# A change to a kernel

A Trainium2 kernel in Tile for eight cores. Each change is traced through the code before it is run; then its result is given, and at the end why.

## The inputs

From the reference program:

~~~python
kernel_name = 'mk_macaron_d1_jaxref_r8_190ac3'
~~~

The reference program's inputs, by name, type and shape, before any split over the cores:

~~~text
L0_attn_queries: bfloat16 [16, 256, 128]
L0_attn_keys: bfloat16 [1, 512, 128]
L0_attn_values: bfloat16 [1, 512, 128]
L0_attn_Wq_w: bfloat16 [128, 128]
L0_attn_Wq_b: bfloat16 [128]
L0_attn_Wk_w: bfloat16 [128, 128]
L0_attn_Wk_b: bfloat16 [128]
L0_attn_Wv_w: bfloat16 [128, 128]
L0_attn_Wv_b: bfloat16 [128]
L0_ffn_ln_scale: bfloat16 [128]
L0_ffn_ln_bias: bfloat16 [128]
L0_ffn_gate_w: bfloat16 [8, 128]
L0_ffn_Wg: bfloat16 [8, 128, 256]
L0_ffn_Wu: bfloat16 [8, 128, 256]
L0_ffn_Wd: bfloat16 [8, 256, 128]
L0_ffn_sWg: bfloat16 [128, 256]
L0_ffn_sWu: bfloat16 [128, 256]
L0_ffn_sWd: bfloat16 [256, 128]
~~~

## The kernel

This version passes the check below. Lines that stand in the diff are not repeated here, as marked.

~~~python
import contextlib
import numpy as np
import ml_dtypes
import concourse.bass as bass
from concourse import mybir
F32 = mybir.dt.float32
BF16 = mybir.dt.bfloat16
ACT = mybir.ActivationFunctionType
OP = mybir.AluOpType
AX = mybir.AxisListType
ENG = mybir.EngineType
EPS = 1e-5
KSHIFT = 0.58
NE = 8
def input_shard_spec():
    return {"L0_attn_queries": (("core_a", "core_b", "hbm"), None, None)}
def _table_f32():
    p = np.arange(128)
    m = (p // 8) % 4
    t = np.zeros((128, 48), np.float32)
    for k in range(128):
        h = k // 8
        if m[k] % 2 == 1:
            t[k, h - 1] = 1.0 / 8
        else:
            t[k, 16 + h + 1] = 1.0 / 8
    for i in range(4):
        t[:, 32 + i] = (m == i) * 8.0 ** -0.5
    t[:, 36] = m % 2 == 0
    t[:, 37] = m % 2 == 1
    t[:, 38:42] = -0.5
    return t
def kernel(tc, ins, outs):
    nc = tc.nc
    V, S, P, T = nc.vector, nc.scalar, nc.gpsimd, nc.tensor
    out = outs[0]
    x_d = ins["L0_attn_queries"]
    a_ = lambda n: ins["L0_attn_" + n]
    f_ = lambda n: ins["L0_ffn_" + n]
    with contextlib.ExitStack() as outer:
        cp = outer.enter_context(tc.sbuf_pool(name="const", bufs=1))
        inner = contextlib.ExitStack()
# ... lines 43 to 52 stand in the diff
            return ap.tile([128, 512], F32, name="acc", tag="acc")
        S.preload_act_table_set("natural_log_exp_and_others")
        x = cp.tile([128, 2, 2, 128], BF16, name="x")
        tab = cp.tile([128, 48], F32, name="tab")
        ident = cp.tile([128, 128], BF16, name="ident")
        tabd = nc.inline_tensor(_table_f32(), name="ktab")
        idd = nc.inline_tensor(np.eye(128).astype(ml_dtypes.bfloat16), name="kid")
        g8 = cp.tile([8, 128], BF16, name="g8")
        sc8 = cp.tile([8, 128], BF16, name="sc8")
        bi8 = cp.tile([8, 128], BF16, name="bi8")
        bcol = cp.tile([128, 2], BF16, name="bcol")
        bvr = cp.tile([1, 128], BF16, name="bvr")
        swg = cp.tile([128, 256], BF16, name="swg")
        swu = cp.tile([128, 256], BF16, name="swu")
        swd = cp.tile([128, 2, 128], BF16, name="swd")
        kv = cp.tile([128, 2, 4, 128], BF16, name="kv")
        wqkv = cp.tile([128, 3, 128], BF16, name="wqkv")
        xr = x_d.rearrange("b (p j) c -> b p (j c)", j=2)
        r1 = lambda a: a.rearrange("(o h) -> o h", o=1)
# ... lines 72 to 85 stand in the diff
            lst, key, shape = {"g": (wg, "Wg", [128, 2, 256]), "u": (wu, "Wu", [128, 2, 256]), "d": (wd, "Wd", [128, 2, 2, 128])}[kind]
            t = cp.tile(shape, BF16, name=f"w{kind}{e0}")
            pat = "e (p c) h -> p e c h" if kind == "d" else "e h i -> h e i"
            ld(t[:], f_(key)[e0:e0 + 2].rearrange(pat, c=2) if kind == "d" else f_(key)[e0:e0 + 2].rearrange(pat))
# ... lines 90 to 121 stand in the diff
            for t in range(nt):
                V.bn_stats(st[:, t], src[:, t])
            for t in range(nt):
                V.bn_aggr(mv[:, t], st[:, t])
            return mv
        def prsqrt(var, nt, nm):
            a = wp.tile([128, nt], F32, name=nm + "a")
            r = wp.tile([128, nt], F32, name=nm + "r")
            V.tensor_scalar(a[:], var, EPS, None, OP.add)
            P.tensor_tensor(r[:], a[:], tab[:, 38:38 + nt], OP.pow)
            return r
        def normalize(src, mv, r, nt, nm):
            xf = wp.tile([128, nt, 128], BF16, name=nm + "xf")
            for t in range(nt):
                V.tensor_scalar(xf[:, t], src[:, t], mv[:, t, 0:1], r[:, t:t + 1], OP.subtract, OP.mult)
            return xf
        def transp(src, n, o, eng=None):
            ps = pss(BF16)
# ... lines 140 to 182 stand in the diff
                T.matmul(ps2[:, t * 128:(t + 1) * 128], w[:, t].rearrange("p a b -> p (a b)"), ident[:],
# ... lines 184 to 202 stand in the diff
            def mm(self, ps, u, kind):
                n, first = self.n, True
                for k, e in enumerate(u):
                    wv = self.w(e)[kind][:, :].rearrange("p (i c) -> p c i", c=2)
                    src = self.xfT if (e < 0 or kind == 0) else self.xs[e][:]
                    for c in range(2):
# ... lines 209 to 236 stand in the diff
                    V.tensor_tensor(h[:, 0:m], s[:, 0:m], pu[:, 0:m], OP.mult)
                else:
                    V.scalar_tensor_tensor(h[:, 0:m], s[:, 0:m], sc, pu[:, 0:m], OP.mult, OP.mult)
                self.h[i] = h
            def down(self):
                i = self.nd
                self.nd += 1
                u, h, n = self.units[i], self.h[i], self.n
                for k, e in enumerate(u):
                    D = self.w(e)[2]
                    for c in range(2):
                        for j in range(n // 128):
                            o = (2 * k + c) * n + j * 128
# ... lines 250 to 277 stand in the diff
            gsum = cp.tile([8, 2], F32, name="gsum")
# ... lines 279 to 290 stand in the diff
            V.tensor_copy(ghl[:].rearrange("p a b -> p (a b)"), gp[:, 0:16])
# ... lines 292 to 327 stand in the diff
            kT = wp.tile([128, 512], F32, name="kT")
            kmax = cp.tile([128, 1], F32, name="kmax")
            kof = cp.tile([128, 4], F32, name="kof")
# ... lines 331 to 357 stand in the diff
            okt = wp.tile([128, 64], BF16, name="okt")
            qT = [cp.tile([128, 256], BF16, name=f"qT{b}") for b in range(2)]
            xfT1 = [wp.tile([128, 256], BF16, name=f"xfT1{b}") for b in range(2)]
            xfT2 = [cp.tile([128, 256], BF16, name=f"xfT2{b}") for b in range(2)]
            def pre_attn(b):
                xv = x1[:, 2 * b:2 * b + 2]
                F[b].result(xv, x[:, b])
                mv = stats(xv, 2, f"l1{b}")
                r = prsqrt(mv[:, :, 1], 2, f"l1{b}")
                xf = normalize(xv, mv, r, 2, f"l1{b}")
                rr = wp.tile([128, 2, 2], F32, name=f"rr{b}")
                V.tensor_scalar(rr[:, :, 0], r[:], 1.0, None, OP.add)
                V.scalar_tensor_tensor(rr[:, :, 1], r[:], -1.0, mv[:, :, 0], OP.mult, OP.mult)
                for t in range(2):
                    P.tensor_scalar(x1s[:, 2 * b + t], xv[:, t], rr[:, t, 0:1], rr[:, t, 1:2], OP.mult, OP.add)
                yield
                transp(xf, 2, xfT1[b][:])
                yield
                qps = pss()
                T.matmul(qps[:, 0:256], wqkvT[:, 0:128], xfT1[b][:], start=True, stop=True)
                V.tensor_scalar(qT[b][:].rearrange("p (s j) -> p j s", j=2), qps[:, 0:256].rearrange("p (j s) -> p j s", j=2),
                                bqk[:, 0:1], 0.0, OP.add, OP.max)
                yield
# ... lines 381 to 411 stand in the diff
                V.tensor_copy(ab[:, 0:2 * n], acc[:, 0:2 * n])
                yield
                sps = pss()
                for j in range(nj):
                    T.matmul(sps[:, j * 16:(j + 1) * 16], ab[:, j * 128:(j + 1) * 128], tab[:, 0:16], start=(j == 0), stop=False, skip_group_check=True)
                    T.matmul(sps[:, j * 16:(j + 1) * 16], ab[:, n + j * 128:n + (j + 1) * 128], tab[:, 16:32], start=False, stop=True, skip_group_check=True)
                rs = rp.tile([128, 32], F32, name="rs", tag="rs", bufs=2)
                rb = rp.tile([128, 2, 16, 8], BF16, name="rb", tag="rb", bufs=2)
                V.reciprocal(rs[:, 0:nj * 16], sps[:, 0:nj * 16])
                V.tensor_copy(rb[:, 0:nj], rs[:, 0:nj * 16].rearrange("p (a b) -> p a b", a=nj).unsqueeze(3).to_broadcast([128, nj, 16, 8]))
                n1 = rp.tile([128, 256], F32, name="n1", tag="n1", bufs=2)
                P.tensor_scalar(n1[:, 0:n], ab[:, n:2 * n], tab[:, 37:38], 0.0, OP.mult, OP.add)
                V.scalar_tensor_tensor(n1[:, 0:n], ab[:, 0:n], tab[:, 36:37], n1[:, 0:n], OP.mult, OP.add)
                yield
                rps = pss()
                for j in range(nj):
                    T.matmul(rps[:, j * 128:(j + 1) * 128], rb[:, j].rearrange("p a b -> p (a b)"), ident[:], start=(j == 0), stop=True, skip_group_check=True)
                V.tensor_tensor(n1[:, 0:n], n1[:, 0:n], rps[:, 0:n], OP.mult)
                xv = x2[:, 2 * b + j0:2 * b + j0 + nj]
                V.tensor_tensor(xv, n1[:, 0:n].rearrange("p (j c) -> p j c", c=128), x1s[:, 2 * b + j0:2 * b + j0 + nj], OP.add)
                mv = stats(xv, nj, nm + "l")
                r = prsqrt(mv[:, :, 1], nj, nm + "l")
                xf = normalize(xv, mv, r, nj, nm + "l")
                vv = wp.tile([128, 2, nj], F32, name=nm + "vv")
                V.tensor_tensor(vv[:, 0], r[:], r[:], OP.mult)
                V.tensor_tensor(vv[:, 1], vv[:, 0], mv[:, :, 1], OP.mult)
                rt = prsqrt(vv[:, 1], nj, nm + "t")
                if check:
                    cl = rp.tile([128, 32], F32, name="cl", tag="cl", bufs=2)
                    V.tensor_scalar(cl[:, 0:nj * 16], rs[:, 0:nj * 16], 1e-30, 1e30, OP.max, OP.min)
                    o = (2 * b + j0) * 16
                    V.tensor_tensor(okt[:, o:o + nj * 16], cl[:, 0:nj * 16], rs[:, 0:nj * 16], OP.is_equal)
                yield
# ... lines 445 to 473 stand in the diff
                T.matmul(vps[:, t * 128:(t + 1) * 128], ones[0:1, :], bvr[:], start=False, stop=True, skip_group_check=True)
            for m in range(4):
                o1 = 8 * (m ^ 1)
                P.memset(va[:, :, :, m, o1:o1 + 8], 1.0)
                V.tensor_scalar(va[:, :, :, m, 8 * m:8 * m + 8],
                                vps[:].rearrange("p (t g m d) -> p t g m d", t=4, g=4, m=4)[:, :, :, m, :], 0.0, None, OP.max)
            pieces = [Attn(0, 0, 256), Attn(1, 0, 128), Attn(1, 128, 128)]
# ... lines 481 to 539 stand in the diff
            F2[1].gate()
# ... lines 541 to 564 stand in the diff
            F2[2].down()
            F2[2].result(y[2][:], xres[2])
            fl = pss()
            T.matmul(fl[0:1, 0:64], ones[:, 0:1], okt[:], start=True, stop=True)
            flag = cp.tile([1, 1], mybir.dt.int32, name="flag")
            V.tensor_reduce(flag[:], fl[0:1, 0:64], AX.X, OP.min)
        inner.close()
        good = nc.values_load(flag[0:1, 0:1], min_val=0, max_val=128)
        with tc.If(good < 128, preferred_fallthrough_block=False):
            wp, rp, pp, sp, ap = open_pools("f")
            for b in range(2):
                acc = new_acc()
                first = True
                for h in range(16):
                    g, m = divmod(h, 4)
# ... lines 580 to 594 stand in the diff
                            T.matmul(acc[32 * g:32 * g + 32, o:o + 128], va[:, t, g, m], pT[:, t * 128:(t + 1) * 128],
                                     start=(m == 0 and j == 0 and t == 0), stop=(m >= 2 and t == 3), skip_group_check=True,
                                     tile_position=(0, 32 * g))
                R = Ffn(xfT2[b][:], 256, None)
# ... lines 599 to 607 stand in the diff
                else:
                    for i in (1, 2):
                        V.scalar_tensor_tensor(y[i][:, 0], R.acc[:, (i - 1) * 128:i * 128], 0.5, xres[i][:, 0], OP.mult, OP.add)
            inner.close()
        ov = out.rearrange("(r b) (p j) c -> b p r (j c)", b=2, j=2)
        with tc.collective(replica_groups=[list(range(8))], shared_outs=[e[:] for e in every], sems=3) as cc:
            for b in range(3):
                cc.remote_dma_broadcast_einops(every[b][:], y[b][:].rearrange("p t c -> p (t c)"), remote_sem=cc.sems[b], repeat="R p f -> S p R f")
            for b in range(3):
                cc.wait_inc(cc.sems[b], 16, acquire=[every[b][:]])
        nc.sync.dma_start(ov[0], every[0][:])
        nc.sync.dma_start(ov[1][:, :, 0:128], every[1][:])
        nc.sync.dma_start(ov[1][:, :, 128:256], every[2][:])
~~~

## The check

Each version is built for the chip and then run in the instruction-level simulator with its race detector on. The run must end, and the outputs must be finite and agree with the reference within bounds. A version can fail by a data race, a semaphore race, a deadlock, NaN or inf, wrong values, a read of memory that it has not written, or a refusal by the build. The simulator fills memory that was never written with NaN and refuses most reads of bytes that still belong to an earlier tile. Tile gives a tile its slot at its first write; tiles of one tag take their slots in the order in which the code first writes them, while other ready work may be reordered; a deadlock over slots is found when the kernel is built. The race detector takes semaphore waits and drains, with what follows from them, as order. Queue order serves between TensorE's matmuls and transposes, except in the row-tile case below; on another engine it does not order a compute instruction's write after an earlier compute instruction's read, whatever the distance. It also counts as data races, when nothing orders them, two engines on one PSUM bank and 32-partition quadrant, reads included; two matmuls from different row tiles of one tiling mode into one bank and quadrant; and two Pool instructions in which different Q7 cores both read or both write the same 16 partitions, the cores being counted from each operand's start partition. A wait on an engine's compute instruction covers its earlier compute instructions. Most reads of SBUF or PSUM bytes last written under another tensor's name are refused, padding included.

## Change 1, to the kernel above

~~~diff
--- before.py
+++ after.py
@@ -43,10 +43,10 @@
         def open_pools(tag):
             e = inner.enter_context
             return (e(tc.sbuf_pool(name="work" + tag, bufs=1)), e(tc.sbuf_pool(name="rot" + tag, bufs=4)),
-                    e(tc.psum_pool(name="ps" + tag, bufs=4)), e(tc.psum_pool(name="sm" + tag, bufs=2)), e(tc.psum_pool(name="acc" + tag, bufs=2)))
+                    e(tc.psum_pool(name="ps" + tag, bufs=2)), e(tc.psum_pool(name="sm" + tag, bufs=2)), e(tc.psum_pool(name="acc" + tag, bufs=2)))
         wp, rp, pp, sp, ap = open_pools("")
         def psw(dtype=F32):
-            return pp.tile([128, 512], dtype, name="pw", tag="pw")
+            return pp.tile([128, 1024], dtype, name="pw", tag="pw")
         def pss(dtype=F32):
             return sp.tile([128, 512], dtype, name="psm", tag="psm")
         def new_acc():
@@ -72,14 +72,19 @@
         ld = nc.sync.dma_start
         ld(x[:, 0].rearrange("p j c -> p (j c)"), xr[0])
         S.dma_start(ident[:], idd[:])
+        ld(x[:, 1].rearrange("p j c -> p (j c)"), xr[1])
         S.dma_start(g8[:], f_("gate_w")[:, :])
-        P.dma_start(sc8[:], r1(f_("ln_scale")).to_broadcast([8, 128]))
-        P.dma_start(bi8[:], r1(f_("ln_bias")).to_broadcast([8, 128]))
+        ld(sc8[:], r1(f_("ln_scale")).to_broadcast([8, 128]))
+        ld(wqkv[:, 1], a_("Wk_w")[:, :])
+        ld(bi8[:], r1(f_("ln_bias")).to_broadcast([8, 128]))
+        ld(kv[:, 0], a_("keys")[0].rearrange("(p t) c -> p t c", t=4))
         ld(swg[:], f_("sWg")[:, :])
-        ld(x[:, 1].rearrange("p j c -> p (j c)"), xr[1])
+        P.dma_start(bcol[:, 1:2], a_("Wk_b").rearrange("(p o) -> p o", o=1))
+        P.dma_start(wqkv[:, 0], a_("Wq_w")[:, :])
+        P.dma_start(wqkv[:, 2], a_("Wv_w")[:, :])
+        P.dma_start(kv[:, 1], a_("values")[0].rearrange("(p t) c -> p t c", t=4))
         P.dma_start(tab[:], tabd[:])
         P.dma_start(bcol[:, 0:1], a_("Wq_b").rearrange("(p o) -> p o", o=1))
-        P.dma_start(bcol[:, 1:2], a_("Wk_b").rearrange("(p o) -> p o", o=1))
         P.dma_start(bvr[:], r1(a_("Wv_b")))
         wg, wu, wd = [None] * NE, [None] * NE, [None] * NE
         def load_w(kind, e0):
@@ -90,32 +95,27 @@
             for k in range(2):
                 lst[e0 + k] = t[:, k]
         load_w("g", 0)
+        load_w("g", 2)
         ld(swu[:], f_("sWu")[:, :])
-        load_w("g", 2)
-        ld(wqkv[:, 1], a_("Wk_w")[:, :])
-        ld(kv[:, 0], a_("keys")[0].rearrange("(p t) c -> p t c", t=4))
+        load_w("g", 4)
         load_w("u", 0)
-        load_w("g", 4)
+        load_w("g", 6)
         ld(swd[:], f_("sWd").rearrange("(p c) h -> p c h", c=2))
+        load_w("u", 2)
         load_w("d", 0)
-        load_w("g", 6)
-        load_w("u", 2)
+        load_w("u", 4)
         load_w("d", 2)
-        load_w("u", 4)
+        load_w("u", 6)
         load_w("d", 4)
-        load_w("u", 6)
         load_w("d", 6)
-        ld(wqkv[:, 0], a_("Wq_w")[:, :])
-        ld(wqkv[:, 2], a_("Wv_w")[:, :])
-        ld(kv[:, 1], a_("values")[0].rearrange("(p t) c -> p t c", t=4))
-        wrep = [[cp.tile([128, 2, 4, 32], BF16, name=f"wrep{i}{b}") for b in range(2)] for i in range(2)]
+        wrep0 = cp.tile([128, 4, 4, 32], BF16, name="wrep0")
+        wrep1 = [cp.tile([128, 2, 4, 32], BF16, name=f"wrep1{b}") for b in range(2)]
         va = cp.tile([128, 4, 4, 4, 32], BF16, name="va")
         ones = cp.tile([128, 128], BF16, name="ones")
         ones8 = cp.tile([8, 128], F32, name="ones8")
         V.memset(ones[:], 1.0)
         V.memset(ones8[:], 1.0)
-        for b in range(2):
-            V.memset(wrep[0][b][:].bitcast(F32), 0.0)
+        V.memset(wrep0[:].bitcast(F32), 0.0)
         def stats(src, nt, nm):
             st = wp.tile([128, nt, 6], F32, name=nm + "st")
             mv = wp.tile([128, nt, 2], F32, name=nm + "mv")
@@ -140,43 +140,46 @@
             for t in range(n):
                 T.transpose(ps[:, t * 128:(t + 1) * 128], src[:, t], ident[:])
             (eng or V.tensor_copy)(o, ps[:, 0:n * 128])
-        def route_a(srcT, r, nt, nm):
+        def logits(parts, r, nt, nm):
             ps = pss()
             for t in range(nt):
+                srcT, o = parts[t]
                 for k in range(2):
-                    T.matmul(ps[:, t * 8:t * 8 + 8], srcT[:, t * 128:(t + 1) * 128], ghl[:, k],
+                    T.matmul(ps[:, t * 8:t * 8 + 8], srcT[:, o:o + 128], ghl[:, k],
                              start=(t == 0 and k == 0), stop=(k == 1), skip_group_check=True)
             B3 = [128, nt, 8]
             l = wp.tile(B3, F32, name=nm + "l")
             d = wp.tile(B3, F32, name=nm + "d")
+            k = wp.tile(B3, F32, name=nm + "k")
             m8 = wp.tile(B3, F32, name=nm + "m8")
             for t in range(nt):
                 V.scalar_tensor_tensor(l[:, t], ps[:, t * 8:t * 8 + 8], r[:, t:t + 1], cst[:], OP.mult, OP.add)
             for t in range(nt):
                 V.max(m8[:, t], l[:, t])
-            for t in range(nt):
-                V.tensor_scalar(d[:, t], l[:, t], m8[:, t, 0:1], None, OP.subtract)
-            return l, d, m8
-        def route_b(lds, w, nt, nm):
-            l, d, m8 = lds
+            V.tensor_tensor(d[:], l[:], m8[:, :, 0:1].to_broadcast(B3), OP.subtract)
+            V.tensor_tensor(k[:], l[:], m8[:, :, 1:2].to_broadcast(B3), OP.is_ge)
+            return d, k
+        def top2(dk, w, nt, nm, use_exp):
+            d, k = dk
             B3 = [128, nt, 8]
             e = wp.tile(B3, F32, name=nm + "e")
-            q = wp.tile(B3, F32, name=nm + "q")
             v = wp.tile(B3, F32, name=nm + "v")
-            th = wp.tile(B3, F32, name=nm + "th")
             den = wp.tile([128, nt], F32, name=nm + "den")
-            S.activation(th[:], d[:], ACT.Tanh, scale=0.5)
-            V.tensor_scalar(v[:], th[:], -1.0, 1.0, OP.mult, OP.add)
-            V.reciprocal(v[:], v[:])
-            V.scalar_tensor_tensor(e[:], th[:], 1.0, v[:], OP.add, OP.mult)
-            for t in range(nt):
-                V.scalar_tensor_tensor(q[:, t], l[:, t], m8[:, t, 1:2], e[:, t], OP.is_ge, OP.mult)
-            V.scalar_tensor_tensor(v[:], e[:], EPS, q[:], OP.mult, OP.add)
+            if use_exp:
+                S.activation(e[:], d[:], ACT.Exp)
+            else:
+                th = wp.tile(B3, F32, name=nm + "th")
+                S.activation(th[:], d[:], ACT.Tanh, scale=0.5)
+                V.tensor_scalar(v[:], th[:], -1.0, 1.0, OP.mult, OP.add)
+                V.reciprocal(v[:], v[:])
+                V.scalar_tensor_tensor(e[:], th[:], 1.0, v[:], OP.add, OP.mult)
+            V.tensor_tensor(k[:], k[:], e[:], OP.mult)
+            V.scalar_tensor_tensor(v[:], e[:], EPS, k[:], OP.mult, OP.add)
             V.tensor_reduce(den[:], v[:], AX.X, OP.add)
             V.reciprocal(den[:], den[:])
-            V.tensor_tensor(w[:, :, :, 0:8], q[:].unsqueeze(2).to_broadcast([128, nt, 4, 8]),
+            V.tensor_tensor(w[:, :, :, 0:8], k[:].unsqueeze(2).to_broadcast([128, nt, 4, 8]),
                             den[:].unsqueeze(2).unsqueeze(3).to_broadcast([128, nt, 4, 8]), OP.mult)
-        def route_c(w, xfT, nt, nm):
+        def weight_rows(w, nt, nm):
             n = nt * 128
             ps2 = pss()
             for t in range(nt):
@@ -184,19 +187,32 @@
                          start=(t == 0), stop=True, skip_group_check=True)
             wT = wp.tile([128, n], BF16, name=nm + "wT")
             V.tensor_copy(wT[:], ps2[:, 0:n])
-            xs = []
+            return wT
+        def expert_inputs(wT, xfTs, nm, on_dve=()):
+            n = wT.shape[1]
+            m = n // len(xfTs)
+            res = [[] for _ in xfTs]
+            bcs = []
             for e in range(NE):
-                bc = rp.tile([128, n], BF16, name="wbc", tag="wbc")
-                xe = wp.tile([128, n], BF16, name=f"{nm}xe{e}")
+                bc = rp.tile([128, n], BF16, name="wbc", tag=f"wbc{n}", bufs=8 if n == 512 else 12)
                 V.stream_shuffle(bc[:].bitcast(F32), wT[:].bitcast(F32), [e] * 32)
-                P.tensor_tensor(xe[:], xfT, bc[:], OP.mult)
-                xs.append(xe)
-            return xs
+                bcs.append(bc)
+                if on_dve:
+                    xe = wp.tile([128, m], BF16, name=f"{nm}xe0{e}")
+                    (V if e in on_dve else P).tensor_tensor(xe[:], xfTs[0], bc[:, 0:m], OP.mult)
+                    res[0].append(xe)
+            for i in range(1 if on_dve else 0, len(xfTs)):
+                for e in range(NE):
+                    xe = wp.tile([128, m], BF16, name=f"{nm}xe{i}{e}")
+                    P.tensor_tensor(xe[:], xfTs[i], bcs[e][:, i * m:(i + 1) * m], OP.mult)
+                    res[i].append(xe)
+            return res
         class Ffn:
             def __init__(self, xfT, n, acc):
                 self.xfT, self.n, self.acc = xfT, n, acc
                 self.s, self.h, self.xs, self.first = {}, {}, None, True
                 self.units = [[-1]] + [[e] for e in range(NE)] if n == 256 else [[-1], [0, 1], [2, 3], [4, 5], [6, 7]]
+                self.groups = [[0]] + [[i, i + 1] for i in range(1, len(self.units), 2)]
                 self.ng, self.nu, self.nd = 0, 0, 0
             def w(self, e):
                 return (swg, swu, swd) if e < 0 else (wg[e], wu[e], wd[e])
@@ -209,28 +225,30 @@
                         o = (2 * k + c) * n
                         T.matmul(ps[:, o:o + n], wv[:, c], src, start=first, stop=True, skip_group_check=True)
                         first = False
+                return len(u) * 2 * n
             def gate(self, tanh=False):
-                i = self.ng
+                us = self.groups[self.ng]
                 self.ng += 1
-                u = self.units[i]
-                m = len(u) * 2 * self.n
                 pg = psw()
-                self.mm(pg, u, 0)
-                s = rp.tile([128, 512], BF16, name="silu", tag="silu", bufs=24)
+                m = 0
+                for z, i in enumerate(us):
+                    m = z * 512 + self.mm(pg[:, z * 512:(z + 1) * 512], self.units[i], 0)
+                s = rp.tile([128, 1024], BF16, name="silu", tag="silu", bufs=12)
                 if tanh:
-                    th = rp.tile([128, 512], BF16, name="th", tag="th", bufs=3)
+                    th = rp.tile([128, 1024], BF16, name="th", tag="th", bufs=3)
                     S.activation(th[:, 0:m], pg[:, 0:m], ACT.Tanh, scale=0.5)
-                    V.scalar_tensor_tensor(s[:, 0:m], th[:, 0:m], 1.0, pg[:, 0:m], OP.add, OP.mult)
+                    for z in range(len(us)):
+                        c = slice(z * 512, min(m, z * 512 + 512))
+                        V.scalar_tensor_tensor(s[:, c], th[:, c], 1.0, pg[:, c], OP.add, OP.mult)
                 else:
                     S.activation(s[:, 0:m], pg[:, 0:m], ACT.Silu)
-                self.s[i] = (s, 0.5 if tanh else None)
-            def up(self, pool=None):
+                for z, i in enumerate(us):
+                    self.s[i] = (s[:, z * 512:(z + 1) * 512], 0.5 if tanh else None)
+            def up(self):
                 i = self.nu
                 self.nu += 1
-                u = self.units[i]
-                m = len(u) * 2 * self.n
-                pu = (pool or pss)()
-                self.mm(pu, u, 1)
+                pu = pss()
+                m = self.mm(pu, self.units[i], 1)
                 h = rp.tile([128, 512], BF16, name="h", tag="h", bufs=8)
                 s, sc = self.s[i]
                 if sc is None:
@@ -250,28 +268,30 @@
                             T.matmul(self.acc[:, j * 128:(j + 1) * 128], h[:, o:o + 128], D[:, c],
                                      start=self.first, stop=(e == NE - 1 and c == 1), skip_group_check=True)
                             self.first = False
-            def ud(self, pool=None):
-                self.up(pool)
+            def ud(self):
+                self.up()
                 if self.nu >= 2:
                     self.down()
             def result(self, dst, res):
                 V.scalar_tensor_tensor(dst, self.acc[:, 0:self.n].rearrange("p (j c) -> p j c", c=128), 0.5, res, OP.mult, OP.add)
         with tc.manual_schedule(engines={ENG.PE, ENG.Activation}):
-            rcp = wp.tile([128, 2, 2, 2], F32, name="rcp")
+            rcp = wp.tile([128, 2, 4], F32, name="rcp")
             ghl = cp.tile([128, 2, 8], BF16, name="ghl")
             cst = cp.tile([128, 8], F32, name="cst")
             xfT0 = [wp.tile([128, 256], BF16, name=f"xfT0{b}") for b in range(2)]
             xraw = [wp.tile([128, 256], BF16, name=f"xraw{b}") for b in range(2)]
-            mv0 = [None, None]
-            def ln0(b):
-                mv0[b] = stats(x[:, b], 2, f"l0{b}")
-                V.tensor_scalar(rcp[:, b, 0], mv0[b][:, :, 1], EPS, None, OP.add)
-                V.tensor_scalar(rcp[:, b, 1], mv0[b][:, :, 1], 1.0 + EPS, EPS * EPS, OP.mult, OP.add)
-                S.activation(rcp[:, b], rcp[:, b], ACT.Ln)
-                S.activation(rcp[:, b], rcp[:, b], ACT.Exp, scale=-0.5)
-            ln0(0)
-            transp(x[:, 0], 2, xraw[0][:])
-            xf = normalize(x[:, 0], mv0[0], rcp[:, 0, 0], 2, "l00")
+            st0 = wp.tile([128, 4, 6], F32, name="st0")
+            mv0 = wp.tile([128, 4, 2], F32, name="mv0")
+            for b in range(2):
+                transp(x[:, b], 2, xraw[b][:], S.copy)
+                for j in range(2):
+                    V.bn_stats(st0[:, 2 * b + j], x[:, b, j])
+            for t in range(4):
+                V.bn_aggr(mv0[:, t], st0[:, t])
+            V.tensor_scalar(rcp[:, 0], mv0[:, :, 1], EPS, None, OP.add)
+            V.tensor_scalar(rcp[:, 1], mv0[:, :, 1], 1.0 + EPS, EPS * EPS, OP.mult, OP.add)
+            S.activation(rcp[:], rcp[:], ACT.Ln)
+            S.activation(rcp[:], rcp[:], ACT.Exp, scale=-0.5)
             gsr = cp.tile([8, 128], F32, name="gsr")
             gcr = cp.tile([8, 128], F32, name="gcr")
             gsc = cp.tile([8, 128], F32, name="gsc")
@@ -279,12 +299,12 @@
             ghr = cp.tile([8, 2, 128], BF16, name="ghr")
             dg = cp.tile([8, 8], F32, name="dg")
             V.scalar_tensor_tensor(gsr[:], g8[:], 1.0, sc8[:], OP.mult, OP.mult, accum_out=gsum[:, 0:1])
+            V.scalar_tensor_tensor(gcr[:], gsum[:, 0:1].to_broadcast([8, 128]), -1.0 / 128, gsr[:], OP.mult, OP.add)
+            xf = [normalize(x[:, 0], mv0[:, 0:2], rcp[:, 0, 0:2], 2, "l00"), None]
+            V.tensor_copy(ghr[:, 0], gcr[:])
             V.scalar_tensor_tensor(gsc[:], g8[:], 1.0, bi8[:], OP.mult, OP.mult, accum_out=gsum[:, 1:2])
-            V.scalar_tensor_tensor(gcr[:], gsum[:, 0:1].to_broadcast([8, 128]), -1.0 / 128, gsr[:], OP.mult, OP.add)
-            V.tensor_copy(ghr[:, 0], gcr[:])
             V.tensor_tensor(ghr[:, 1], gcr[:], ghr[:, 0], OP.subtract)
             V.tensor_scalar(dg[:], ident[0:8, 0:8], gsum[:, 1:2], None, OP.mult)
-            transp(xf, 2, xfT0[0][:])
             gp = pss(BF16)
             for k in range(2):
                 T.transpose(gp[:, k * 8:k * 8 + 8], ghr[:, k], ident[0:8, 0:8])
@@ -292,36 +312,34 @@
             gp2 = pss()
             T.matmul(gp2[:, 0:8], ones8[:], dg[:], start=True, stop=True, skip_group_check=True)
             V.tensor_copy(cst[:], gp2[:, 0:8])
+            dk = logits([(xraw[0], 0), (xraw[0], 128), (xraw[1], 0), (xraw[1], 128)], rcp[:, 1], 4, "r0")
+            transp(xf[0], 2, xfT0[0][:])
+            xf[1] = normalize(x[:, 1], mv0[:, 2:4], rcp[:, 0, 2:4], 2, "l01")
+            top2(dk, wrep0, 4, "r0", True)
+            S.preload_act_table(ACT.Silu)
             F = [Ffn(xfT0[b][:], 256, None) for b in range(2)]
             F[0].acc = new_acc()
             F[1].acc = new_acc()
-            ln0(1)
-            S.preload_act_table(ACT.Silu)
-            F[0].gate()
-            lds = route_a(xraw[0], rcp[:, 0, 1], 2, "r00")
-            xf = normalize(x[:, 1], mv0[1], rcp[:, 1, 0], 2, "l01")
-            route_b(lds, wrep[0][0], 2, "r00")
-            F[0].gate()
-            transp(xf, 2, xfT0[1][:])
-            transp(x[:, 1], 2, xraw[1][:])
             F[0].gate()
             F[0].gate()
-            F[0].ud()
-            F[0].xs = route_c(wrep[0][0], xfT0[0][:], 2, "r00")
+            transp(xf[1], 2, xfT0[1][:])
+            wT0 = weight_rows(wrep0, 4, "r0")
+            F[0].xs, F[1].xs = expert_inputs(wT0, [xfT0[0][:], xfT0[1][:]], "a", on_dve=(0, 1, 3, 5, 7))
+            F[0].ud()
             F[0].gate()
-            lds1 = route_a(xraw[1], rcp[:, 1, 1], 2, "r01")
+            F[0].ud()
+            F[0].ud()
             F[0].gate()
+            F[0].ud()
+            F[0].ud()
             F[0].gate()
             F[0].ud()
-            F[0].gate()
-            F[0].gate()
-            F[0].ud()
-            route_b(lds1, wrep[0][1], 2, "r01")
+            F[0].ud()
             F[1].gate()
             F[0].ud()
             F[1].gate()
             F[0].ud()
-            F[1].xs = route_c(wrep[0][1], xfT0[1][:], 2, "r01")
+            F[0].down()
             wqkvT = wp.tile([128, 384], BF16, name="wqkvT")
             keysT = wp.tile([128, 512], BF16, name="keysT")
             valsT = wp.tile([128, 512], BF16, name="valsT")
@@ -331,27 +349,6 @@
             bqk = cp.tile([128, 2], F32, name="bqk")
             kTm = [cp.tile([128, 512], BF16, name=f"kTm{m}") for m in range(4)]
             V.tensor_copy(bqk[:], bcol[:])
-            F[1].gate()
-            F[0].ud()
-            F[1].gate()
-            transp(wqkv, 3, wqkvT[:], S.copy)
-            transp(kv[:, 0], 4, keysT[:], S.copy)
-            F[0].ud()
-            F[1].gate()
-            F[1].gate()
-            kps = psw()
-            T.matmul(kps[:], wqkvT[:, 128:256], keysT[:], start=True, stop=True)
-            V.tensor_scalar(kT[:], kps[:], bqk[:, 1:2], 0.0, OP.add, OP.max)
-            V.tensor_reduce(kmax[:], kT[:], AX.X, OP.max)
-            V.tensor_scalar(kof[:], tab[:, 32:36], kmax[:], -KSHIFT, OP.mult, OP.mult)
-            F[0].ud()
-            F[1].gate()
-            F[1].gate()
-            F[1].gate()
-            transp(kv[:, 1], 4, valsT[:], S.copy)
-            F[0].ud()
-            S.preload_act_table(ACT.Exp)
-            F[0].down()
             x1 = wp.tile([128, 4, 128], F32, name="x1")
             x1s = cp.tile([128, 4, 128], F32, name="x1s")
             x2 = cp.tile([128, 4, 128], F32, name="x2")
@@ -381,31 +378,32 @@
             class Attn:
                 def __init__(self, b, q0, n):
                     self.b, self.q0, self.n, self.acc = b, q0, n, None
-                    self.steps = [(m, [2 * tp, 2 * tp + 1]) for m in range(4) for tp in range(2)] if n == 256 else [(m, [0, 1, 2, 3]) for m in range(4)]
+                    w = 256 // n
+                    self.steps = [(m, list(range(t, t + w))) for m in range(4) for t in range(0, 4, w)]
                     self.p = {}
-                def S(self, k, gs):
+                def S(self, k):
                     m, tl = self.steps[k]
                     n, q = self.n, qT[self.b]
-                    ps = [psw() for g in gs]
+                    ps = psw()
                     for i, t in enumerate(tl):
-                        for z, g in enumerate(gs):
+                        for g in range(4):
                             rs_ = slice(32 * g, 32 * g + 32)
-                            T.matmul(ps[z][:, i * n:(i + 1) * n], kTm[m][rs_, t * 128:(t + 1) * 128], q[rs_, self.q0:self.q0 + n],
-                                     start=(i == 0), stop=True, skip_group_check=True)
-                    for z, g in enumerate(gs):
-                        p = rp.tile([128, 512], BF16, name="p", tag="p", bufs=12)
-                        S.activation(p[:], ps[z][:], ACT.Exp)
-                        self.p[k, g] = p
+                            o = g * 256 + i * n
+                            T.matmul(ps[:, o:o + n], kTm[m][rs_, t * 128:(t + 1) * 128], q[rs_, self.q0:self.q0 + n],
+                                     start=(i == 0 and g % 2 == 0), stop=True, skip_group_check=True)
+                    p = rp.tile([128, 4, 256], BF16, name="p", tag="p", bufs=8)
+                    S.activation(p[:].rearrange("p a b -> p (a b)"), ps[:], ACT.Exp)
+                    self.p[k] = p
                 def av(self, k):
                     m, tl = self.steps[k]
                     n = self.n
                     o = (m % 2) * n
                     for i, t in enumerate(tl):
                         for g in range(4):
-                            T.matmul(self.acc[32 * g:32 * g + 32, o:o + n], va[:, t, g, m], self.p[k, g][:, i * n:(i + 1) * n],
+                            T.matmul(self.acc[32 * g:32 * g + 32, o:o + n], va[:, t, g, m], self.p[k][:, g, i * n:(i + 1) * n],
                                      start=(m == 0 and t == 0), stop=(m >= 2 and t == 3), skip_group_check=True,
                                      tile_position=(0, 32 * g))
-            def chain(b, j0, nj, acc, F2, check=True, nm=""):
+            def chain(b, j0, nj, acc, F2, check=True, nm="", use_exp=True):
                 n = nj * 128
                 nm = f"{nm}c{b}{j0}"
                 ab = rp.tile([128, 512], F32, name="ab", tag="ab", bufs=2)
@@ -445,29 +443,41 @@
                 xT = xfT2[b][:, j0 * 128:j0 * 128 + n]
                 transp(xf, nj, xT)
                 yield
-                l = route_a(xT, rt, nj, nm)
-                yield
-                w = wrep[1][b][:, j0:j0 + nj]
-                route_b(l, w, nj, nm)
-                yield
-                F2.xs = route_c(w, xT, nj, nm)
+                dk = logits([(xT, j * 128) for j in range(nj)], rt, nj, nm)
+                yield
+                w = wrep1[b][:, j0:j0 + nj]
+                top2(dk, w, nj, nm, use_exp)
+                yield
+                wT = weight_rows(w, nj, nm)
+                F2.xs = expert_inputs(wT, [xT], nm, on_dve=() if b == 0 else (0, 1, 2, 4, 6))[0]
                 yield
             def nxt(g):
                 if g is not None:
                     next(g, None)
             g0 = pre_attn(0)
             nxt(g0)
+            F[1].gate()
             F[1].ud()
-            F[1].ud()
+            transp(wqkv, 3, wqkvT[:], S.copy)
+            transp(kv[:, 0], 4, keysT[:], S.copy)
+            F[1].gate()
+            kps = pss()
+            T.matmul(kps[:], wqkvT[:, 128:256], keysT[:], start=True, stop=True)
+            S.activation(kT[:], kps[:], ACT.Relu, bias=bqk[:, 1:2])
+            V.tensor_reduce(kmax[:], kT[:], AX.X, OP.max)
+            V.tensor_scalar(kof[:], tab[:, 32:36], kmax[:], -KSHIFT, OP.mult, OP.mult)
+            F[1].gate()
             nxt(g0)
-            F[1].ud()
+            S.preload_act_table(ACT.Exp)
+            transp(kv[:, 1], 4, valsT[:], S.copy)
+            nxt(g0)
             for m in range(4):
                 S.activation(kTm[m][:], kT[:], ACT.Identity, scale=tab[:, 32 + m:33 + m], bias=kof[:, m:m + 1])
-            nxt(g0)
+            F[1].ud()
             V.memset(va[:].bitcast(F32), 0.0)
             for b in range(2):
-                V.memset(wrep[1][b][:].bitcast(F32), 0.0)
-            vps = psw()
+                V.memset(wrep1[b][:].bitcast(F32), 0.0)
+            vps = pss()
             for t in range(4):
                 T.matmul(vps[:, t * 128:(t + 1) * 128], valsT[:, t * 128:(t + 1) * 128], wqkvT[:, 256:384], start=(t == 0), stop=False, skip_group_check=True)
             for t in range(4):
@@ -481,59 +491,59 @@
             F2 = [Ffn(xfT2[0][:], 256, None), Ffn(xfT2[1][:, 0:128], 128, None), Ffn(xfT2[1][:, 128:256], 128, None)]
             seq = [(i, k) for i, a in enumerate(pieces) for k in range(len(a.steps))]
             g1 = pre_attn(1)
-            c0 = c1 = None
-            def start_chain(i):
+            ch = [None] * 3
+            def start_chain(i, use_exp=True):
                 a = pieces[i]
-                return chain(a.b, a.q0 // 128, a.n // 128, a.acc, F2[i])
-            pieces[0].S(0, (0, 1))
-            pieces[0].S(0, (2, 3))
-            def slot(n):
-                nonlocal c0, c1
-                if n < 6:
-                    F[1].ud()
-                elif n < 16:
-                    if n == 6:
-                        F[1].down()
-                    if n in (6, 9, 11):
-                        nxt(g1)
-                else:
-                    i = n - 16
-                    if i == 0:
-                        c0 = start_chain(0)
-                    if i < 7:
-                        nxt(c0)
-                    if i == 8:
-                        c1 = start_chain(1)
-                        F2[0].acc = new_acc()
-                    if i >= 8 and i < 15:
-                        nxt(c1)
-                    if i >= 5 and i < 14:
-                        F2[0].gate(True)
-                    if i >= 8:
-                        F2[0].ud()
-            n = 0
-            for z, (i, k) in enumerate(seq):
+                ch[i] = chain(a.b, a.q0 // 128, a.n // 128, a.acc, F2[i], use_exp=use_exp)
+            plan = {}
+            def at(n, *fs):
+                plan.setdefault(n, []).extend(fs)
+            for n in range(7):
+                at(n, F[1].ud)
+            at(7, F[1].down, lambda: nxt(g1))
+            at(10, lambda: nxt(g1))
+            at(12, lambda: nxt(g1))
+            at(16, lambda: start_chain(0))
+            for n in (16, 17, 18, 21, 22, 23, 24):
+                at(n, lambda: nxt(ch[0]))
+            for n in (22, 23, 25, 27, 29):
+                at(n, lambda: F2[0].gate(True))
+            def acc20():
+                F2[0].acc = new_acc()
+            at(24, lambda: start_chain(1), acc20)
+            for n in (24, 25, 26, 28, 29, 30, 31):
+                at(n, lambda: nxt(ch[1]))
+            for n in (26, 27, 28, 29, 30, 31):
+                at(n, F2[0].ud)
+            pieces[0].acc = new_acc()
+            pieces[0].S(0)
+            pend = []
+            for n, (i, k) in enumerate(seq):
                 a = pieces[i]
-                if k == 0:
+                if a.acc is None:
                     a.acc = new_acc()
-                nx = seq[z + 1] if z + 1 < len(seq) else None
-                if nx:
-                    pieces[nx[0]].S(nx[1], (0, 1))
-                slot(n)
-                n += 1
-                if nx:
-                    pieces[nx[0]].S(nx[1], (2, 3))
-                a.av(k)
-                slot(n)
-                n += 1
+                if n + 1 < len(seq):
+                    pieces[seq[n + 1][0]].S(seq[n + 1][1])
+                if len(pend) >= 2 or (pend and pend[-1][0] is not a):
+                    for b_, k_ in pend:
+                        b_.av(k_)
+                    pend = []
+                pend.append((a, k))
+                for f in plan.get(n, ()):
+                    f()
+            for b_, k_ in pend:
+                b_.av(k_)
             S.preload_act_table(ACT.Silu)
             y = [cp.tile([128, 2, 128], BF16, name="y0"), cp.tile([128, 1, 128], BF16, name="y1"), cp.tile([128, 1, 128], BF16, name="y2")]
             every = [cp.tile([128, 8, 256], BF16, name="ev0"), cp.tile([128, 8, 128], BF16, name="ev1"), cp.tile([128, 8, 128], BF16, name="ev2")]
             xres = [x2[:, 0:2], x2[:, 2:3], x2[:, 3:4]]
-            c2 = start_chain(2)
+            start_chain(2, False)
+            c2 = ch[2]
             nxt(c2)
             F2[0].ud()
             nxt(c2)
+            F2[0].ud()
+            F2[0].ud()
             F2[0].down()
             F2[0].result(y[0][:], xres[0])
             F2[1].acc = new_acc()
@@ -541,24 +551,20 @@
             F2[1].gate()
             nxt(c2)
             F2[1].gate()
-            F2[1].ud(psw)
-            F2[1].ud(psw)
-            F2[1].gate()
+            F2[1].ud()
             nxt(c2)
-            F2[1].gate()
+            F2[1].ud()
             nxt(c2)
-            F2[1].ud(psw)
             F2[2].gate()
             nxt(c2)
-            F2[2].gate()
-            F2[1].ud(psw)
+            F2[1].ud()
+            F2[1].ud()
             F2[2].gate()
             nxt(c2)
-            F2[1].ud(psw)
+            F2[1].ud()
             F2[1].down()
             F2[1].result(y[1][:], xres[1])
             F2[2].acc = new_acc()
-            F2[2].gate()
             F2[2].gate()
             for _ in range(5):
                 F2[2].ud()
@@ -580,15 +586,15 @@
                     rs_ = slice(32 * g, 32 * g + 32)
                     for j in range(2):
                         ps = psw()
-                        T.matmul(ps[:], qT[b][rs_, j * 128:(j + 1) * 128], kTm[m][rs_, :], start=True, stop=True)
+                        T.matmul(ps[:, 0:512], qT[b][rs_, j * 128:(j + 1) * 128], kTm[m][rs_, :], start=True, stop=True)
                         mx = rp.tile([128, 1], F32, name="fmx", tag="fmx", bufs=2)
-                        V.tensor_reduce(mx[:], ps[:], AX.X, OP.max, negate=True)
-                        p = rp.tile([128, 512], BF16, name="p", tag="p", bufs=12)
-                        S.activation(p[:], ps[:], ACT.Exp, bias=mx[:])
+                        V.tensor_reduce(mx[:], ps[:, 0:512], AX.X, OP.max, negate=True)
+                        p = rp.tile([128, 512], BF16, name="fp", tag="fp", bufs=3)
+                        S.activation(p[:], ps[:, 0:512], ACT.Exp, bias=mx[:])
                         pt = pss(BF16)
                         for t in range(4):
                             T.transpose(pt[:, t * 128:(t + 1) * 128], p[:, t * 128:(t + 1) * 128], ident[:])
-                        pT = rp.tile([128, 512], BF16, name="p", tag="p", bufs=12)
+                        pT = rp.tile([128, 512], BF16, name="fpT", tag="fpT", bufs=3)
                         V.tensor_copy(pT[:], pt[:, 0:512])
                         o = (m % 2) * 256 + j * 128
                         for t in range(4):
@@ -599,9 +605,10 @@
                 for _ in chain(b, 0, 2, acc, R, check=False, nm="f"):
                     pass
                 R.acc = new_acc()
-                for _ in range(9):
+                for _ in range(5):
                     R.gate(True)
-                    R.ud()
+                    for _ in R.groups[R.ng - 1]:
+                        R.ud()
                 R.down()
                 if b == 0:
                     R.result(y[0][:], xres[0])
~~~

### Trace

1. The diff, hunk by hunk.
 - Pools: `ps` bufs 4→2, while a `psw` tile becomes [128, 1024] F32, 4 KiB, two banks.
 - Loads are reordered and some change queue. `wrep0` is one tile for both batches; `wrep1` is per batch.
 - `logits`, `top2`, `weight_rows` and `expert_inputs` replace `route_a/b/c`; tags are `wbc512` (8), `wbc256` and `wbc128` (12).
 - `Ffn.gate` handles unit pairs through `groups`; `silu` is [128, 1024] × 12, `th` × 3.
 - Prologue: statistics for four tiles at once, `rcp` [128, 2, 4], `S.copy` evacuations.
 - The F[0]/F[1] calls move, and `kps` and `vps` use `pss`.
 - `Attn.S` puts all four head groups in one `psw` tile, with a single Exp over 1024 columns; `p` is [128, 4, 256] × 8.
 - The slots become `plan`, and `av` is delayed through `pend`.
 - The fallback uses tags `fp` and `fpT`, and `ps[:, 0:512]`.

2. PSUM space. `ps` takes 2 tiles × 2 banks = 4, `sm` 2, `acc` 2: 8 of 8 banks. Does a matmul cross a bank? `mm` gets `pg[:, z * 512:(z + 1) * 512]`, one bank for each z. The Activation read of `pg[:, 0:m]` spans two banks, and the Trainium skill (Advanced Engine Details) states that one instruction may read several PSUM banks. Fits.

3. Loads. Every moved destination (`x[:, 1]`, `wqkv`, `kv`, `bcol`, `sc8`, `bi8`) is still loaded in full once: `kv[:, 0]` and `kv[:, 1]`, three `wqkv` slices, two `bcol` columns. The new order of `load_w` still covers g, u and d at 0, 2, 4 and 6. No unwritten byte here.

4. Prologue. `mv0[:, t]` is written for t = 0..3 before `rcp[:, 0]` reads `mv0[:, :, 1]`, shape [128, 4]. `rcp[:, 1]` goes to `logits` as r with `r[:, t:t + 1]`, four columns. `normalize` receives `mv0[:, 2:4]` and `rcp[:, 0, 2:4]` for batch 1. `ghl` and `cst` are written before `logits`. Shapes and writers agree.

5. Routing. Does `top2` give the old values? Formerly e = (1+th)/(1−th) with th = tanh(d/2), which equals exp(d). `use_exp` computes that directly, and `k` is the is_ge mask multiplied by e, the old `q`. `weight_rows` with nt = 4 fills `ps2` columns 0..511, one bank, and only t = 0 has start. In `expert_inputs`, n = 512 and m = 256; `bc[:, 0:m]` serves batch 0 and `bcs[e][:, 256:512]` batch 1. Eight `wbc512` tiles are live at once against bufs = 8. A deadlock there is ruled out.

6. Gate and up counts. For n = 256, 9 units give groups [0], [1,2], [3,4], [5,6], [7,8]: 5 gates. F[0] has 2 + 3 gates, each pair before the ups that read it. F[1] has 2 gates in the prologue and 3 after `pre_attn(0)`; its ups are 1 + 1 + 7 from `plan` = 9, then `down` at n = 7. F2[0] has gates at 22, 23, 25, 27 and 29, and ups 6 + 3 = 9. For n = 128 there are 3 groups; the first has m = 256, and `up` reads `s[:, 0:256]`, exactly what was written. At most ten `silu` tiles could be live from two Ffns, under 12.

7. Attention steps. With `w = 256 // n`, piece 0 (n = 256) has w = 1, so 4 × 4 = 16 steps with `tl=[t]`. Pieces 1 and 2 (n = 128) have w = 2, 8 steps each. `seq` has 32 entries, which matches a plan up to 31.

8. Accumulator slots. `pieces[0].acc` follows F[0].acc, consumed by F[0].result in the first `nxt(g0)`. `pieces[1].acc` is made at n = 16, after F[1].result at n = 7. `pieces[2].acc` is made at n = 24 and first written in the flush at n = 26; chain 0 has copied piece 0's accumulator at n = 16. F2[0].acc is first written by the `down` at n = 27, after chain 1's copy at n = 24. No cycle.

9. `Attn.S`, by hand for piece 0, k = 0, m = 0, t = 0. The matmuls are:
 - g = 0: `kTm[0][0:32, 0:128]` and `q[0:32, 0:256]`, output `ps[:, 0:256]`, start True.
 - g = 1: rows 32:64, output `ps[:, 256:512]`, start False.
 - g = 2: rows 64:96, output `ps[:, 512:768]`, start True.
 - g = 3: rows 96:128, output `ps[:, 768:1024]`, start False.
 In bytes of the tile, g = 0 fills 0..1023 and g = 1 fills 1024..2047, both in the first 2 KiB bank. g = 2 and g = 3 share the second. All outputs have 128 partitions, so all four quadrants.

10. Is the accumulation flag right? g = 0 clears bank 0; g = 1 finds its columns' bits clear and overwrites them, provided it lands after g = 0. The columns are disjoint, so in strict order the values would be right.

11. Is that order given? Operands starting at partition 32g select row group 32g with K = 32, so g = 0 and g = 1 are different row tiles of one tiling mode; the Trainium skill (TensorE: Matmul & The Clock Gate) describes slices at partitions 32i running concurrently, starts about 4 ns apart. The PSUM page of the Trainium skill quotes the vendor that different row tiles may not access one PSUM bank at the same time, software having to synchronise them, and reports error 1004 or silently wrong sums for such writes into one bank and quadrant.

12. Could something between them order the pair? They are consecutive in the loop `for g in range(4)`, both on TensorE, with no wait and no other engine between. Tile gives two TensorE writes only queue order within a tile, and the check excludes row tiles from queue order. The old code had `ps = [psw() for g in gs]`, one bank per row group, so its pairs never met. The new `o = g * 256 + i * n` removes that separation.

13. Middle and last trips. Piece 1, k = 0, tl = [0, 1], n = 128: g = 0 takes columns 0:128 and 128:256, g = 1 takes 256:384 and 384:512, all bank 0 again. Piece 2's last step, m = 3, tl = [2, 3], repeats that pattern. Every one of the 32 steps has the conflict.

14. Remaining places. In `av` the groups differ by column tile, `tile_position=(0, 32 * g)`, with disjoint output partitions; the rows are all 128, so no row-tile conflict arises. In the fallback each row group writes its own `psw` tile, `ps[:, 0:512]`, so that part stays separate. SBUF growth is small: `silu` stays 24 KiB, `th` gains 3, `p` gains 4, `wbc` about 15.

15. Ranking. The first `pieces[0].S(0)` puts row tiles 0 and 32 into one bank and the same quadrants with nothing ordering them, on every schedule. The earlier phases show no build refusal, no deadlock and no unwritten read. The forecast is a data race, a PSUM bank conflict between two matmuls, first met at the g = 0 and g = 1 score matmuls.

Verdict before the run: it fails with a data race (chance of passing: 4 in 100).

### Result

The version failed with a data race.

~~~text
concourse.bass_interp.WorkerRaceCondition: Worker process crashed during simulation: 1 (exit code 1), 2 (exit code 1), 3 (exit code 1), 4 (exit code 1), 5 (exit code 1), 6 (exit code 1), 7 (exit code 1), 8 (exit code 1)
Worker 1 raised bass_rust.PsumBankConflict: PSUM bank conflict (core 0): PE WRITE(pw_588) and the earlier PE WRITE(pw_588) both use PSUM bank 0, partitions 0-31, and nothing orders them: the earlier instruction is PE instruction #289 and engine PE is only synchronized with PE instructions through #263. PSUM collision: two Tensor Engine matmuls from different row tiles (stationary operands at SBUF partitions 0 and 32, tiling mode 32x128) write the same PSUM bank quadrant (partitions 0-127 and 0-127) without ordering. The PE array runs different row tiles of one tiling mode concurrently; on trn2 [cut]
Prior Instruction I-589 :  PE Matmult out=[dt.float32@pw_588_set:[[1024, 128], [1, 256]]] in=[dt.bfloat16@qT0_473_set:[[256, 32], [1, 256]], dt.bfloat16@kTm0_464_set:[[512, 32], [1, 128]]] start_tensor_calc=True stop_tensor_calc=True tile_size=(32, 128) tile_position=(0, 0) ldweights=False  layer=timed_kernel
Current Instruction I-590 :  PE Matmult out=[dt.float32@pw_588_set+256:[[1024, 128], [1, 256]]] in=[dt.bfloat16@qT0_473_set+8192:[[256, 32], [1, 256]], dt.bfloat16@kTm0_464_set+16384:[[512, 32], [1, 128]]] start_tensor_calc=False stop_tensor_calc=True tile_size=(32, 128) tile_position=(32, 0) ldweights=False  layer=timed_kernel
Prior Instruction Traceback:
File "kernel.py", line 519, in kernel
pieces[0].S(0)
File "kernel.py", line 392, in S
T.matmul(ps[:, o:o + n], kTm[m][rs_, t * 128:(t + 1) * 128], q[rs_, self.q0:self.q0 + n],
~~~

## Trying a fix

Steps 11 and 12 found this fault: I-589 and I-590 are the g = 0 and g = 1 score matmuls, row tiles 0 and 32, both writing `pw_588` in bank 0. The offset +256 comes from `o = g * 256 + i * n`; each row tile needs its own bank.

~~~diff
--- before.py
+++ after.py
@@ -379,27 +379,27 @@
                 def __init__(self, b, q0, n):
                     self.b, self.q0, self.n, self.acc = b, q0, n, None
-                    w = 256 // n
-                    self.steps = [(m, list(range(t, t + w))) for m in range(4) for t in range(0, 4, w)]
+                    w = 512 // n
+                    self.steps = [(m, list(range(t, t + w)), gs) for m in range(4) for t in range(0, 4, w) for gs in ((0, 1), (2, 3))]
                     self.p = {}
                 def S(self, k):
-                    m, tl = self.steps[k]
+                    m, tl, gs = self.steps[k]
                     n, q = self.n, qT[self.b]
                     ps = psw()
                     for i, t in enumerate(tl):
-                        for g in range(4):
+                        for z, g in enumerate(gs):
                             rs_ = slice(32 * g, 32 * g + 32)
-                            o = g * 256 + i * n
+                            o = z * 512 + i * n
                             T.matmul(ps[:, o:o + n], kTm[m][rs_, t * 128:(t + 1) * 128], q[rs_, self.q0:self.q0 + n],
-                                     start=(i == 0 and g % 2 == 0), stop=True, skip_group_check=True)
-                    p = rp.tile([128, 4, 256], BF16, name="p", tag="p", bufs=8)
+                                     start=(i == 0), stop=True, skip_group_check=True)
+                    p = rp.tile([128, 2, 512], BF16, name="p", tag="p", bufs=8)
                     S.activation(p[:].rearrange("p a b -> p (a b)"), ps[:], ACT.Exp)
                     self.p[k] = p
                 def av(self, k):
-                    m, tl = self.steps[k]
+                    m, tl, gs = self.steps[k]
                     n = self.n
                     o = (m % 2) * n
                     for i, t in enumerate(tl):
-                        for g in range(4):
-                            T.matmul(self.acc[32 * g:32 * g + 32, o:o + n], va[:, t, g, m], self.p[k][:, g, i * n:(i + 1) * n],
+                        for z, g in enumerate(gs):
+                            T.matmul(self.acc[32 * g:32 * g + 32, o:o + n], va[:, t, g, m], self.p[k][:, z, i * n:(i + 1) * n],
                                      start=(m == 0 and t == 0), stop=(m >= 2 and t == 3), skip_group_check=True,
                                      tile_position=(0, 32 * g))
~~~

Each step now gives two row tiles a full bank apiece: 512 columns at `z * 512`, with `start` on each bank's first matmul. The steps stay 16, 8 and 8, so `plan`, `pend`, the `p` bytes and the slot order hold. In `av` every quadrant still meets m = 0, t = 0 first, so its start comes before its other sums. The remaining risk is a later fault that the first stop hid, in the rescheduled gates or chains. Chance of passing: 82 in 100.

The patched version passed the check.

The run confirms that the patched version is free of reported races and agrees with the reference; it was not run on a chip. The patch cures the fault: each of the two row tiles in a step writes a bank of its own. It keeps the single Exp over 1024 columns but gives up scoring four head groups in one step, so two row tiles and, in `av`, two column tiles stand side by side instead of four.

## Why change 1 failed

The deciding rule comes from the message, and the PSUM page cited in step 11 states it too: two matmuls from different row tiles of one tiling mode may not write one PSUM bank and quadrant unless software orders them. Disjoint columns do not lift it.

Before the change `ps = [psw() for g in gs]` gave each head group a one-bank tile, so two row tiles never shared a bank without a wait.

The fault is real on a chip too: that page reports error 1004 for such pairs at four or more fp32 columns per matmul, and these write 256 in piece 0 and 128 in the others.

The trace in hindsight. Steps 9, 11 and 12 decided the case, and they hold. Step 10's question, whether the g = 1 write lands after the g = 0 clear, was not run, because the detector stopped first; in the patched version it no longer arises. The patched version keeps the pools, `plan`, the gate and up counts and the 32 entries of `seq`, so its pass supports the space, count and slot arguments of steps 2, 6, 7 and 8. It showed no second fault.

To carry over. When matmuls with 32-row operands at different start partitions are packed into one larger PSUM tile, work out the bank of each output in bytes: unordered row tiles of one tiling mode that write the same quadrant need separate banks, even where their columns are disjoint.
